# A change to a kernel

A Trainium2 kernel in raw Bass. Each change is traced through the code before it is run; then its result is given, and at the end why.

## The inputs

From the reference program:

~~~python
kernel_name = 'mk_gnn_preln_d2_gnn_r8_4cfd62'
~~~

The reference program's inputs, by name, type and shape:

~~~text
x: float32 [6250, 128]
src: int32 [200000]
dst: int32 [200000]
edge_attr_64: float32 [200000, 64]
edge_weight: float32 [200000]
L0_gnn_We1: float32 [64, 128]
L0_gnn_be1: float32 [128]
L0_gnn_We2: float32 [128, 128]
L0_gnn_be2: float32 [128]
L0_gnn_Wt: float32 [1, 128]
L0_gnn_bt: float32 [128]
L0_gnn_Wn1: float32 [256, 128]
L0_gnn_bn1: float32 [128]
L0_gnn_Wn2: float32 [128, 128]
L0_gnn_bn2: float32 [128]
L1_gnn_W1: float32 [128, 128]
L1_gnn_b1: float32 [128]
L1_gnn_W2: float32 [128, 128]
L1_gnn_b2: float32 [128]
~~~

## The kernel

This version passes the check below. Parts that the changes do not touch are left out, as marked.

~~~python
from contextlib import ExitStack
import concourse.bass as bass
from concourse import mybir
F32 = mybir.dt.float32
F32R = mybir.dt.float32r
BF16 = mybir.dt.bfloat16
F16 = mybir.dt.float16
I32 = mybir.dt.int32
ALU = mybir.AluOpType
ACT = mybir.ActivationFunctionType
AX = mybir.AxisListType
P = 128
D = 128
K_EDGE = 64
N_NODES = 6250
N_EDGES = 200000
EPS = 1e-5
NT = -(-N_NODES // P)
GT = 7
NG = NT // GT
N_PAD = NT * P
assert NG * GT == NT
TB = 4
BLK = TB * P
RING = 4
NPAIR = -(-N_EDGES // (2 * BLK * RING)) * RING
NBODY = NPAIR // RING
NB = 2 * NPAIR
NTILE = NB * TB
E_PAD = NTILE * P
W_LOG2 = 6
W = 1 << W_LOG2
ACC = N_PAD + W
NBP = 98
NBJ = NB // NBP
assert NBP * NBJ == NB
MAX_SWEEPS = N_PAD // W + 1
FULL_TILES = N_EDGES // P
TAIL = N_EDGES % P
assert TAIL in (0, 32, 64, 96)
CW = 10
CK = CW * NT
CB = 4
NCB = 28
NWIN = CB * NCB
C_NODES = NWIN * CW
assert CK <= 512 and NWIN <= P and NCB < NBODY
ROUND = 1.5 * 2.0 ** 23
VISIT = 512
assert VISIT > NB
NP3 = 3
ZK = NP3 * NP3
def gnn_program(nc, x, ea, ew, src, src_tiles, dst_tiles, dst_blocks, We1, be1, We2, be2, Wt, bt, Wn1, bn1, Wn2, bn2,
                W1, b1, W2, b2, out):
    ctx = ExitStack()
    with ctx:
        def sb(name, shape, dt=F32):
            return ctx.enter_context(nc.sbuf_tensor(name, shape, dt))
        def sem(name):
            return ctx.enter_context(nc.semaphore(name))
        def dram(name, shape, dt=F32):
            return nc.dram_tensor(name, shape, dt, kind="Internal").ap()
        table0 = dram("table0", (N_PAD, D))
        table1 = dram("table1", (N_PAD, D))
# ... lines 65 to 68 left out
        xs = sb("xs", [P, NT, D])
        nodes = sb("nodes", [P, NT, D])
# ... lines 71 to 73 left out
        half = sb("half", [P, NT])
        var = sb("var", [P, NT])
        rstd = sb("rstd", [P, NT])
        shift = sb("shift", [P, NT])
# ... lines 78 to 90 left out
        wt_f = sb("wt_f", [ZK, D])
        wt_p = sb("wt_p", [ZK, NP3, D], BF16)
# ... lines 93 to 95 left out
        EC = E_PAD // P
        sizes = [EC, NP3 * EC // 2, RING * BLK, RING * BLK, 2 * BLK]
        arena = sb("arena", [P, sum(sizes)])
        cuts = [sum(sizes[:i]) for i in range(len(sizes) + 1)]
        ew_f, ew_p, ea_s, ew_s, hid = (arena[:, a:b] for a, b in zip(cuts, cuts[1:]))
        ew_p = ew_p.bitcast(BF16).rearrange("p (i c) -> p i c", i=NP3)
# ... lines 102 to 104 left out
        src_t, src_b, key, rel_add = (arena[:, i * NTILE:(i + 1) * NTILE] for i in range(4))
        src_i = rel_add.bitcast(I32)
        c_sums = arena[:, 4 * NTILE:4 * NTILE + NT * CB * CW].rearrange("p (a n) -> p a n", a=NT)
        assert 4 * NTILE + NT * CB * CW <= sum(sizes)
# ... lines 109 to 121 left out
        win_off = sb("win_off", [P, NWIN])
        iota_b = sb("iota_b", [P, P], F16)
        iota_k = sb("iota_k", [P, CK], F16)
        zeros = sb("zeros", [1, CK], BF16)
        hot_src = sb("hot_src", [P, TB, P], BF16)
        hot_key = sb("hot_key", [P, TB, CK], BF16)
        rel = sb("rel", [P, NTILE])
        idx = sb("idx", [P, RING, 2 * TB], I32)
        rows = sb("rows", [P, RING, 2, TB, D])
        tw = sb("tw", [P, 2, BLK])
        ef = sb("ef", [P, 2, BLK])
        msg = sb("msg", [P, 2, TB, D])
        stage, stage2 = (a[:, :, :].rearrange("p q c -> p (q c)")[:, 0:GT * D].rearrange("p (t d) -> p t d", t=GT)
                         for a in (tw, ef))
        dst_b = rows[:, :, :, :, :].rearrange("p u q t d -> p (u q t d)")[0:NBP, 0:NBJ * BLK].bitcast(I32)\
            .rearrange("p (j c) -> p j c", j=NBJ)
        msg_flat = msg[:, :, :, :].rearrange("p q t d -> p (q t d)")
        meets, meets2 = msg_flat[:, 0:NB], msg_flat[:, NB:2 * NB]
        cand_row, span_row = meets[0:1, :], meets2[0:1, :].bitcast(I32)
        hot = sb("hot", [P, 2, TB, W], F32R)
        BANK = 512
        ps = ctx.enter_context(nc.psum_tensor("ps", [P, 8 * BANK], F32))
# ... lines 144 to 147 left out
        p_agg = ps[:, 7 * BANK:7 * BANK + 4 * W].rearrange("p (q s w) -> p q s w", q=2, s=2)
        p_iota = ps[:, 7 * BANK + 4 * W:7 * BANK + 5 * W]
        p_c = [ps[:, q * BANK:q * BANK + CK] for q in (0, 1)]
        p_cs = ps[:, 2 * BANK:2 * BANK + CB * CW]
        p_turn = ps[:, 0:GT * D].rearrange("p (t d) -> p t d", t=GT)
        p_prod = ps[:, 2 * BANK:2 * BANK + GT * D].rearrange("p (t d) -> p t d", t=GT)
        ident = sb("ident", [P, P])
# ... lines 155 to 177 left out
        table1_stored = sem("table1_stored")
        in_loaded = [sem(f"in_loaded{u}") for u in range(RING)]
        idx_loaded = [sem(f"idx_loaded{u}") for u in range(RING)]
        gathered = [[sem(f"gathered{u}{q}") for q in (0, 1)] for u in range(RING)]
        pairs_begun = sem("pairs_begun")
        slot_free = sem("slot_free")
# ... lines 184 to 194 left out
        hot_made = sem("hot_made")
# ... lines 196 to 205 left out
        normed1 = sem("normed1")
        staged1 = sem("staged1")
        turned1 = sem("turned1")
        acc1_made = sem("acc1_made")
        idx1_loaded = [sem(f"idx1_loaded{u}") for u in range(RING)]
        gathered1 = [[sem(f"gathered1{u}{q}") for q in (0, 1)] for u in range(RING)]
        slot1_free = sem("slot1_free")
        hot1_made = sem("hot1_made")
        acc1_added = sem("acc1_added")
# ... lines 215 to 218 left out
        c_hot = sem("c_hot")
        c_hot_free = sem("c_hot_free")
        c_built = sem("c_built")
        c_moved = sem("c_moved")
        c_done = sem("c_done")
        c_added = sem("c_added")
# ... lines 225 to 229 left out
        N_PARAMS = 16
        block = ctx.enter_context(nc.Block())
        def load_params(engine):
            return (engine.value_load(params[0:1, 0:1], min_val=1, max_val=MAX_SWEEPS),
                    engine.value_load(params[0:1, 1:2], min_val=0, max_val=NBODY - NCB - 1),
                    engine.value_load(params[0:1, 2:3], min_val=NCB + 1, max_val=MAX_SWEEPS * NBODY),
                    engine.value_load(params[0:1, 3:4], min_val=NCB + 1, max_val=NBODY))
        def body_at(start, b):
            return nc.s_assert_within(start + b, 0, NBODY - 1,
                                      skip_runtime_bounds_check_because="b ends at NBODY - start")
        def group(ap, g):
            return ap[:, bass.ds(g * GT, GT)]
        def acc_group(g, which=0):
            v = acc[:, which, 0:N_PAD].rearrange("f (p t) -> f t p", t=NT)
            return v[:, bass.ds(g * GT, GT), :]
        @block.sync
        def _(sp):
# ... lines 247 to 291 left out
            with sp.Fori(0, sweeps) as s:
                with sp.Fori(0, NBODY) as b:
                    for u in range(RING):
# ... lines 295 to 300 left out
                        sp.dma_start(ew_s[:, u, :, :], ew_v[:, bass.ds(pair, 1), :, :].rearrange("k a q c -> k (a q) c"))\
                          .then_inc(in_loaded[u], 16)
            sp.wait_ge(acc_added, sweeps * NB)
            sp.dma_start(src_i, src_tiles).then_inc(src_loaded, 16)
            sp.dma_start(count_n[:, :], acc[0:1, 1, 0:N_PAD].rearrange("a (p t) -> a p t", t=NT)).then_inc(counts_moved, 16)
            t1 = table1.rearrange("(p t) d -> p t d", t=NT)
            with sp.Fori(0, NG) as g:
                sp.wait_ge(normed1, g + 1)
                sp.dma_start(t1[:, bass.ds(g * GT, GT), :], nodes[:, bass.ds(g * GT, GT), :]).then_inc(table1_stored, 16)
# ... lines 310 to 326 left out
        def _(pool):
            pool.memset(ident[:, :], 0.0).then_inc(consts_made, 1)
            pool.memset(ones[:, :].bitcast(F32), 1.0).then_inc(consts_made, 1)
            pool.iota(iota_s[:, :], pattern=[[1, W]], base=0, channel_multiplier=0,
                      allow_small_or_imprecise_dtypes=True).then_inc(consts_made, 1)
            for to, pattern, base, step in ((iota_b, [[1, P]], 0, 0), (iota_k, [[1, CK]], 0, 0),
                                            (blk_up, [[1, NB]], 1, 0), (blk_down, [[-1, NB]], NB, 0),
                                            (win_low, [[0, 1]], 0, CW), (win_off, [[CK, NWIN]], 0, 0)):
                pool.iota(to[:, :], pattern=pattern, base=base, channel_multiplier=step,
                          allow_small_or_imprecise_dtypes=True).then_inc(consts_made, 1)
            pool.memset(zeros[:, :], 0.0).then_inc(consts_made, 1)
            pool.wait_ge(consts_made, 10)
            pool.affine_select(out=ident[:, :], in_=ident[:, :], compare_op=ALU.not_equal, fill=1.0,
                               base=0, pattern=[[-1, P]], channel_multiplier=1).then_inc(consts_made, 1)
            pool.wait_ge(sweeps_made, 1)
            sweeps, start, total, bodies = load_params(pool)
            def gathers(table, loaded, free, landed, times):
                with pool.Fori(0, times) as b:
                    for u in range(RING):
                        pool.wait_ge(free, b * RING + u + 1)
                        pool.wait_ge(loaded[u], b * 16 + 16)
                        pool.sem_inc(pairs_begun, 1)
                        for q in (0, 1):
                            for t in range(TB):
                                at = q * TB + t
                                pool.indirect_dma_start(
                                    rows[:, u, q, t, :], None, table,
                                    bass.IndirectOffsetOnAxis(ap=idx[:, u, at:at + 1], axis=0))\
                                    .then_inc(landed[u][q], 16)
            pool.wait_ge(table0_stored, 16 * NG)
            gathers(table0, idx_loaded, slot_free, gathered, sweeps * NBODY)
            pool.wait_ge(table1_stored, 16 * NG)
            gathers(table1, idx1_loaded, slot1_free, gathered1, total)
        @block.scalar
        def _(act):
            def root(which):
                act.wait_ge(var_made, which)
                act.activation(var[:, :], var[:, :], ACT.Sqrt).then_inc(root_made, 1)
# ... lines 365 to 377 left out
            def sigmoid(q, n):
                act.wait_ge(z_done, n)
                act.activation(tw[:, q, :], p_z, ACT.Sigmoid, bias=bt_c).then_inc(tw_made, 1)
            def hidden(q, n):
                act.wait_ge(hid_mm, n)
                act.activation(hid[:, q, :], p_hid[q], ACT.Relu, bias=be1_c).then_inc(hid_made, 1)
            def message(q, n):
                act.wait_ge(pre_made, n)
                m = msg[:, q, :, :].rearrange("p t d -> p (t d)")
                act.activation(m, m, ACT.Relu).then_inc(msg_made, 1)
            def pair_step(b, u, first):
                n = b * (2 * RING) + 2 * u
                if not first:
                    act.wait_ge(ef_made, n)
                sigmoid(0, n + 1)
                hidden(0, n + 1)
                if not first:
                    message(0, n - 1)
                hidden(1, n + 2)
                sigmoid(1, n + 2)
                if not first:
                    message(1, n)
# ... lines 400 to 406 left out
            message(1, sweeps * NB)
            act.wait_ge(acc_added, sweeps * NB)
            with act.Fori(0, NG) as g:
                act.wait_ge(upd_mm, g + 1)
                act.activation(stage, acc_group(g), ACT.Copy).then_inc(acc_staged, 1)
            root(2)
            act.wait_ge(stats_made, 2)
            with act.Fori(0, NG) as g:
                for u in range(GT):
                    t = g * GT + u
                    i = act.activation(nodes[:, bass.ds(t, 1), :].rearrange("p a d -> p (a d)"),
                                       xs[:, bass.ds(t, 1), :].rearrange("p a d -> p (a d)"), ACT.Relu,
                                       bias=shift[:, bass.ds(t, 1)], scale=rstd[:, bass.ds(t, 1)])
                i.then_inc(normed1, 1)
            c_to = c_sums.rearrange("p a (i n) -> p i n a", i=CB)
            with act.Fori(0, NCB) as k:
                act.wait_ge(c_done, k + 1)
                for i in range(CB):
                    act.wait_ge(c_built, k * CB + i + 1)
                    act.activation(c_to[:, i, :, :], p_c[i % 2].rearrange("p (n a) -> p n a", a=NT), ACT.Copy)\
                       .then_inc(c_moved, 1)
            with act.Fori(0, NG) as g:
                act.wait_ge(hid2_mm, g + 1)
                act.wait_ge(out_mm, g + 1)
                act.activation(stage, p_turn, ACT.Relu, bias=b1_c).then_inc(hid2_made, 1)
        @block.tensor
        def _(pe):
# ... lines 434 to 450 left out
            def weight_product(u, q):
                pe.matmul(p_z, wt9[:, :], ew_s[:, u, q, :], start=True, stop=True).then_inc(z_done, 1)
            def hidden_product(u, q):
                k = slice(q * K_EDGE, (q + 1) * K_EDGE)
                pe.matmul(p_hid[q], we1[k, :], ea_s[k, u, :], start=True, stop=True).then_inc(hid_mm, 1)
            def edge_product(q, n):
                pe.wait_ge(hid_made, n)
                pe.matmul(p_ef[q], we2[:, :], hid[:, q, :], start=True, stop=True).then_inc(ef_mm, 1)
            def message_product(q, n):
                pe.wait_ge(ef_made, n)
                for t in range(TB):
                    i = pe.matmul(p_pre[q][:, t * D:(t + 1) * D], ef[:, q, t * P:(t + 1) * P], wn1b[:, :],
                                  start=True, stop=True)
                i.then_inc(pre_mm, 1)
            def aggregate(n):
                pe.wait_ge(msg_made, n)
                pe.wait_ge(hot_made, n)
                for q in (0, 1):
                    for t in range(TB):
                        pe.matmul(p_agg[:, q, 0, :], msg[:, q, t, :], hot_f[:, q, t, :],
                                  start=(t == 0), stop=(t == TB - 1))
                    for t in range(TB):
                        i = pe.matmul(p_agg[:, q, 1, :], ones[:, :], hot[:, q, t, :],
                                      start=(t == 0), stop=(t == TB - 1))
                i.then_inc(agg_mm, 1)
# ... lines 476 to 504 left out
            with pe.Fori(0, NG) as g:
                pe.wait_ge(staged1, g + 1)
                pe.wait_ge(acc1_made, g + 1)
                for u in range(GT):
                    i = pe.transpose(p_turn[:, u, :], stage2[:, u, :], ident[:, :])
                i.then_inc(turned1, 1)
            pe.sem_inc(slot1_free, RING)
            pe.sem_inc(c_done, 1)
            def sum_rows(b, u):
                n = b * (2 * RING) + 2 * u
                pe.wait_ge(hot1_made, n + 2)
                for q in (0, 1):
                    pe.wait_ge(gathered1[u][q], b * (16 * TB) + 16 * TB)
                    for t in range(TB):
                        i = pe.matmul(p_agg[:, q, 0, :], rows[:, u, q, t, :], hot_f[:, q, t, :],
                                      start=(t == 0), stop=(t == TB - 1))
                i.then_inc(slot1_free, 1)
            tiles = pe.alloc_register("tiles")
            pe.reg_mov(tiles, 0)
            def count_window(k, i):
                entry = pe.value_load(win_row[0:1, bass.ds(k + i * NCB, 1)], min_val=0, max_val=VISIT * VISIT - 1)
                visits = nc.s_assert_within(entry // VISIT, 1, NB, skip_runtime_bounds_check_because="the entry's form")
                pe.wait_ge(c_moved, k * CB + i + 1)
                pe.matmul(p_c[i % 2], zeros[:, 0:P], zeros[:, :], start=True, stop=False, skip_group_check=True)
                with pe.Fori(0, visits):
                    used = pe.snap(tiles, min_val=0, max_val=NWIN * NTILE)
                    for t in range(TB):
                        pe.wait_ge(c_hot, used + (t + 1))
                        pe.matmul(p_c[i % 2], hot_src[:, t, :], hot_key[:, t, :], start=False, stop=True,
                                  skip_group_check=True).then_inc(c_hot_free, 1)
                    pe.reg_add(tiles, tiles, TB)
                pe.matmul(p_c[i % 2], zeros[:, 0:P], zeros[:, :], start=False, stop=True, skip_group_check=True)\
                  .then_inc(c_built, 1)
            pe.wait_ge(win_loaded, 16)
            pe.wait_ge(normed1, NG)
            with pe.Fori(0, NCB) as k:
                for i in range(CB):
                    count_window(k, i)
                    sum_rows(k, i)
                pe.wait_ge(c_moved, k * CB + CB + 2)
                pe.wait_ge(c_added, k + 1)
                for a in range(NT):
                    i = pe.matmul(p_cs, nodes[:, a, :], c_sums[:, a, :], start=(a == 0), stop=(a == NT - 1))
                i.then_inc(c_done, 1)
            with pe.Fori(NCB, total) as b:
                for u in range(RING):
                    sum_rows(b, u)
            pe.wait_ge(acc1_added, total * (2 * RING))
            pe.sem_inc(out_mm, 1)
            with pe.Fori(0, NG) as g:
# ... lines 555 to 564 left out
        def _(dve):
            step = [0]
            def chain(instruction):
                step[0] += 1
                return instruction.then_inc(dve_chain, 1)
            def settle():
                dve.wait_ge(dve_chain, step[0])
# ... lines 572 to 574 left out
            chain(dve.tensor_reduce(least[:, :], dst_b, AX.X, ALU.min))
            dve.tensor_reduce(great[:, :], dst_b, AX.X, ALU.max).then_inc(base_made, 2)
            dve.wait_ge(ew_loaded, 16)
            dve.wait_ge(params_loaded, 16 * N_PARAMS)
            for whole, parts in ((ew_f, ew_p), (wt_f[:, :], wt_p[:, :, :])):
                for i in range(NP3):
                    last = dve.tensor_copy(parts[:, i, :], whole)
                    if i < NP3 - 1:
                        chain(last)
                        settle()
                        chain(dve.tensor_tensor(whole, whole, parts[:, i, :], ALU.subtract))
                        settle()
                last.then_inc(ew_split, 1)
            def layer_norm_scales(which):
                m_even, s_even, m_odd, s_odd = (stats[:, :, i] for i in (1, 2, 4, 5))
                chain(dve.tensor_tensor(mean[:, :], m_even, m_odd, ALU.add))
                chain(dve.tensor_tensor(half[:, :], m_even, m_odd, ALU.subtract))
                chain(dve.tensor_tensor(var[:, :], s_even, s_odd, ALU.add))
                settle()
                chain(dve.tensor_scalar(mean[:, :], mean[:, :], 0.5, None, ALU.mult))
                chain(dve.tensor_scalar(half[:, :], half[:, :], 0.5, None, ALU.mult))
                settle()
                chain(dve.tensor_tensor(half[:, :], half[:, :], half[:, :], ALU.mult))
                settle()
                chain(dve.scalar_tensor_tensor(out=var[:, :], in0=var[:, :], scalar=1.0 / D, in1=half[:, :],
                                               op0=ALU.mult, op1=ALU.add))
                settle()
                dve.tensor_scalar(var[:, :], var[:, :], EPS, None, ALU.add).then_inc(var_made, 1)
                dve.wait_ge(root_made, which)
                chain(dve.reciprocal(rstd[:, :], var[:, :]))
                settle()
                dve.scalar_tensor_tensor(out=shift[:, :], in0=mean[:, :], scalar=-1.0, in1=rstd[:, :],
                                         op0=ALU.mult, op1=ALU.mult).then_inc(stats_made, 1)
# ... lines 608 to 673 left out
            def first_windows():
                chain(dve.tensor_copy(base_now[:, :], base_all[0:1, :]))
                chain(dve.tensor_tensor(rel[:, :].rearrange("p (n t) -> p n t", t=TB),
                                        dst_t[:, :].rearrange("p (n t) -> p n t", t=TB),
                                        base_all[:, :].rearrange("p (n a) -> p n a", a=1).to_broadcast([P, NB, TB]),
                                        ALU.subtract))
                settle()
                chain(dve.memset(rel[:, FULL_TILES + (TAIL > 0):NTILE], -float(2 * N_PAD)))
                if TAIL:
                    chain(dve.memset(rel[TAIL:P, FULL_TILES:FULL_TILES + 1], -float(2 * N_PAD)))
                settle()
            def next_windows(done, n):
                dve.tensor_scalar(rel[:, :], rel[:, :], float(W), None, ALU.subtract).then_inc(done, 1)
                dve.tensor_scalar(base_now[:, :], base_now[:, :], W, N_PAD, ALU.add, ALU.min).then_inc(done, 1)
                dve.wait_ge(done, n * 2 + 2)
                dve.sem_inc(windows_moved, 1)
            iota_t = p_iota.rearrange("p (a w) -> p a w", a=1).to_broadcast([P, TB, W])
            def one_hot(b, u, q):
                at = b * (RING * 2 * TB) + (2 * u + q) * TB
                r = rel[:, bass.ds(at, TB)].rearrange("p (t a) -> p t a", a=1).to_broadcast([P, TB, W])
                return dve.tensor_tensor(hot[:, q, :, :], iota_t, r, ALU.is_equal)
            first_windows()
            dve.sem_inc(slot_free, RING)
            def window_base(blk):
                return dve.value_load(base_now[0:1, bass.ds(blk, 1)], min_val=0, max_val=N_PAD)
            def add_sums(total, blk, pairs):
                starts = [window_base(blk + q) for q in (0, 1)]
                dve.wait_ge(agg_mm, pairs)
                for q, at in enumerate(starts):
                    to = acc[:, :, bass.ds(at, W)]
                    dve.wait_ge(acc_added, total + q)
                    dve.tensor_tensor(to, p_agg[:, q, :, :], to, ALU.add).then_inc(acc_added, 1)
            def pair_step(s, b, u, first):
                total = s * NB + b * (2 * RING) + 2 * u
                for q in (0, 1):
                    dve.wait_ge(ef_mm, total + q + 1)
                    dve.wait_ge(tw_made, total + q + 1)
                    dve.scalar_tensor_tensor(out=ef[:, q, :], in0=p_ef[q], scalar=be2_c, in1=tw[:, q, :],
                                             op0=ALU.add, op1=ALU.mult).then_inc(ef_made, 1)
                if not first:
                    add_sums(total - 2, b * (2 * RING) + 2 * u - 2, s * NPAIR + b * RING + u)
                for q in (0, 1):
                    one_hot(b, u, q).then_inc(hot_made, 1)
                for q in (0, 1):
                    dve.wait_ge(pre_mm, total + q + 1)
                    dve.wait_ge(gathered[u][q], (s * NBODY + b) * (16 * TB) + 16 * TB)
                    dve.tensor_tensor(msg[:, q, :, :].rearrange("p t d -> p (t d)"), p_pre[q],
                                      rows[:, u, q, :, :].rearrange("p t d -> p (t d)"), ALU.add)\
# ... lines 722 to 736 left out
            with dve.Fori(0, NG) as g:
# ... lines 738 to 749 left out
                i.then_inc(x1_stats, 1)
            dve.wait_ge(x1_stats, NG)
            layer_norm_scales(2)
            dve.sem_inc(acc1_made, 1)
            with dve.Fori(0, NG) as g:
                dve.wait_ge(normed1, g + 1)
                dve.tensor_copy(stage2, group(nodes, g)).then_inc(staged1, 1)
                dve.wait_ge(turned1, g + 1)
                dve.tensor_copy(acc_group(g), p_turn).then_inc(acc1_made, 1)
            first_windows()
            dve.wait_ge(acc1_made, NG + 1)
            def add_sums1(batches, total, blk, pairs):
                starts = [window_base(blk + q) for q in (0, 1)]
                dve.wait_ge(c_added, batches)
                dve.wait_ge(slot1_free, pairs + RING)
                for q, at in enumerate(starts):
                    to = acc[:, 0, bass.ds(at, W)]
                    dve.wait_ge(acc1_added, total + q)
                    dve.tensor_tensor(to, p_agg[:, q, 0, :], to, ALU.add).then_inc(acc1_added, 1)
            def pair_step1(n, b, u, batches):
                for q in (0, 1):
                    one_hot(b, u, q).then_inc(hot1_made, 1)
                add_sums1(batches, n * (2 * RING) + 2 * u, b * (2 * RING) + 2 * u, n * RING + u + 1)
# ... lines 773 to 792 left out
            tiles = dve.alloc_register("tiles")
            dve.reg_mov(tiles, 0)
            def window_hots(k, i):
                win = k + i * NCB
                entry = dve.value_load(win_row[0:1, bass.ds(win, 1)], min_val=0, max_val=VISIT * VISIT - 1)
                first = entry % VISIT
                visits = nc.s_assert_within(entry // VISIT, 1, NB, skip_runtime_bounds_check_because="the entry's form")
                with dve.Fori(0, visits) as v:
                    blk = nc.s_assert_within(first + v, 0, NB - 1,
                                             skip_runtime_bounds_check_because="the last block is below NB")
                    made = dve.snap(tiles, min_val=0, max_val=NWIN * NTILE)
                    for t in range(TB):
                        at = blk * TB + t
                        dve.wait_ge(c_hot_free, made + (t + 1))
                        dve.tensor_scalar(hot_src[:, t, :], iota_b[:, :], src_b[:, bass.ds(at, 1)], None, ALU.is_equal)
                        dve.tensor_scalar(hot_key[:, t, :], iota_k[:, :], win_off[:, bass.ds(win, 1)],
                                          key[:, bass.ds(at, 1)], ALU.add, ALU.is_equal).then_inc(c_hot, 1)
                    dve.reg_add(tiles, tiles, TB)
            dve.wait_ge(win_loaded, 16)
            dve.sem_inc(c_hot_free, TB)
# ... lines 813 to 815 left out
            with dve.Fori(0, NCB) as k:
                at = body_at(start, k)
                for i in range(CB):
                    window_hots(k, i)
                    pair_step1(k, at, i, k + 1)
                dve.wait_ge(c_done, k + 2)
                dve.wait_ge(acc1_added, k * (2 * RING) + 2 * RING)
                to = acc_c[:, bass.ds(k, 1), :, :].rearrange("p a i n -> p (a i) n")
                dve.tensor_tensor(to, p_cs.rearrange("p (i n) -> p i n", i=CB), to, ALU.add).then_inc(c_added, 1)
            with dve.Fori(NCB, bodies) as b:
                for u in range(RING):
                    pair_step1(b, body_at(start, b), u, NCB + 1)
            with dve.If(sweeps > 1):
                body = dve.alloc_register("body")
                dve.reg_mov(body, bodies)
                with dve.Fori(1, sweeps) as s:
                    done = dve.snap(body, min_val=0, max_val=MAX_SWEEPS * NBODY)
                    dve.wait_ge(acc1_added, done * (2 * RING))
                    next_windows(rel1_made, s - 1)
                    with dve.Fori(0, bodies) as b:
                        done = dve.snap(body, min_val=0, max_val=MAX_SWEEPS * NBODY)
                        for u in range(RING):
                            pair_step1(done, body_at(start, b), u, NCB + 1)
# ... lines 839 to 848 left out
def kernel(x, src, dst, edge_attr_64, edge_weight, **w):
# ... lines 850 to 873 left out
    args = {k: nc.dram_tensor(f"in_{k}", a.shape, mybir.dt.from_np(a.dtype), kind="ExternalInput").ap()
            for k, a in arrays.items()}
    out = nc.dram_tensor("out", (P, NT * D), F32, kind="ExternalOutput").ap()
# ... lines 877 to 880 left out
~~~

## The check

Each version is built for the chip and then run in the instruction-level simulator with its race detector on. The run must end, and the outputs must be finite and agree with the reference within bounds. A version can fail by a data race, a semaphore race, a deadlock, NaN or inf, wrong values, a read of memory that it has not written, or a refusal by the build. The simulator fills memory that was never written with NaN and refuses most reads of bytes that still belong to an earlier tile.

## Change 1, to the kernel above

~~~diff
--- before.py
+++ after.py
@@ -40,6 +40,7 @@
 assert TAIL in (0, 32, 64, 96)
 CW = 10
 CK = CW * NT
+CHB = 2
 CB = 4
 NCB = 28
 NWIN = CB * NCB
@@ -61,7 +62,7 @@
         def dram(name, shape, dt=F32):
             return nc.dram_tensor(name, shape, dt, kind="Internal").ap()
         table0 = dram("table0", (N_PAD, D))
-        table1 = dram("table1", (N_PAD, D))
+        table1 = dram("table1", (N_PAD, NP3 * D), BF16)
         ew_rows = dram("ew_rows", (ZK, E_PAD), BF16)
         base_d = dram("base_d", (NB,), I32)
         great_d = dram("great_d", (NB,), I32)
@@ -94,18 +95,25 @@
         ones = sb("ones", [P, P], F32R)
         iota_s = sb("iota_s", [P, W])
         EC = E_PAD // P
+        CROW = CB * CW
+        HOT = CHB * TB * (P + CK) // 2
         sizes = [EC, NP3 * EC // 2, RING * BLK, RING * BLK, 2 * BLK]
-        arena = sb("arena", [P, sum(sizes)])
+        arena = sb("arena", [P, max(sum(sizes), 2 * NTILE + 2 * NT * CROW + HOT)])
         cuts = [sum(sizes[:i]) for i in range(len(sizes) + 1)]
         ew_f, ew_p, ea_s, ew_s, hid = (arena[:, a:b] for a, b in zip(cuts, cuts[1:]))
         ew_p = ew_p.bitcast(BF16).rearrange("p (i c) -> p i c", i=NP3)
         ea_s = ea_s.rearrange("p (u c) -> p u c", u=RING)
         ew_s = ew_s[0:ZK, :].bitcast(BF16).rearrange("p (u q c) -> p u q c", u=RING, q=2)
         hid = hid.rearrange("p (q c) -> p q c", q=2)
-        src_t, src_b, key, rel_add = (arena[:, i * NTILE:(i + 1) * NTILE] for i in range(4))
+        src_b, key, src_t, rel_add = (arena[:, i * NTILE:(i + 1) * NTILE] for i in range(4))
         src_i = rel_add.bitcast(I32)
-        c_sums = arena[:, 4 * NTILE:4 * NTILE + NT * CB * CW].rearrange("p (a n) -> p a n", a=NT)
-        assert 4 * NTILE + NT * CB * CW <= sum(sizes)
+        at = 2 * NTILE
+        c_sums = [arena[:, at + j * NT * CROW:at + (j + 1) * NT * CROW].rearrange("p (a n) -> p a n", a=NT) for j in (0, 1)]
+        at += 2 * NT * CROW
+        hot_src = arena[:, at:at + CHB * TB * P // 2].bitcast(BF16).rearrange("p (h t c) -> p h t c", h=CHB, t=TB)
+        at += CHB * TB * P // 2
+        hot_key = arena[:, at:at + CHB * TB * CK // 2].bitcast(BF16).rearrange("p (h t c) -> p h t c", h=CHB, t=TB)
+        c_rows = sb("c_rows", [CROW, D])
         dst_t = sb("dst_t", [P, NTILE], I32)
         least = sb("least", [NBP, NBJ], I32)
         great = sb("great", [NBP, NBJ], I32)
@@ -123,22 +131,26 @@
         iota_b = sb("iota_b", [P, P], F16)
         iota_k = sb("iota_k", [P, CK], F16)
         zeros = sb("zeros", [1, CK], BF16)
-        hot_src = sb("hot_src", [P, TB, P], BF16)
-        hot_key = sb("hot_key", [P, TB, CK], BF16)
         rel = sb("rel", [P, NTILE])
         idx = sb("idx", [P, RING, 2 * TB], I32)
-        rows = sb("rows", [P, RING, 2, TB, D])
-        tw = sb("tw", [P, 2, BLK])
+        RROW = RING * 2 * TB * D
+        big = sb("big", [P, RROW * NP3 // 2])
+        assert RROW * NP3 // 2 == RROW + 2 * TB * D + 2 * BLK
+        rows = big[:, 0:RROW].rearrange("p (u q t d) -> p u q t d", u=RING, q=2, t=TB)
+        msg_flat = big[:, RROW:RROW + 2 * TB * D]
+        msg = msg_flat.rearrange("p (q t d) -> p q t d", q=2, t=TB)
+        tw = big[:, RROW + 2 * TB * D:RROW + 2 * TB * D + 2 * BLK].rearrange("p (q c) -> p q c", q=2)
+        rows1 = big[:, :].bitcast(BF16).rearrange("p (u q t i d) -> p u q t i d", u=RING, q=2, t=TB, i=NP3)
+        parts = big[:, 0:2 * GT * D * NP3 // 2].bitcast(BF16).rearrange("p (s t i d) -> p s t i d", s=2, t=GT, i=NP3)
+        left = big[:, GT * D * NP3:GT * D * NP3 + GT * D].rearrange("p (t d) -> p t d", t=GT)
         ef = sb("ef", [P, 2, BLK])
-        msg = sb("msg", [P, 2, TB, D])
-        stage, stage2 = (a[:, :, :].rearrange("p q c -> p (q c)")[:, 0:GT * D].rearrange("p (t d) -> p t d", t=GT)
-                         for a in (tw, ef))
-        dst_b = rows[:, :, :, :, :].rearrange("p u q t d -> p (u q t d)")[0:NBP, 0:NBJ * BLK].bitcast(I32)\
-            .rearrange("p (j c) -> p j c", j=NBJ)
-        msg_flat = msg[:, :, :, :].rearrange("p q t d -> p (q t d)")
+        stage, stage2 = (a.rearrange("p q c -> p (q c)")[:, 0:GT * D].rearrange("p (t d) -> p t d", t=GT)
+                         for a in (tw, ef[:, :, :]))
+        dst_b = big[0:NBP, 0:NBJ * BLK].bitcast(I32).rearrange("p (j c) -> p j c", j=NBJ)
         meets, meets2 = msg_flat[:, 0:NB], msg_flat[:, NB:2 * NB]
         cand_row, span_row = meets[0:1, :], meets2[0:1, :].bitcast(I32)
         hot = sb("hot", [P, 2, TB, W], F32R)
+        hot1 = sb("hot1", [P, 2, TB, W], BF16)
         BANK = 512
         ps = ctx.enter_context(nc.psum_tensor("ps", [P, 8 * BANK], F32))
         p_hid = [ps[:, q * BANK:(q + 1) * BANK] for q in (0, 1)]
@@ -148,7 +160,8 @@
         p_agg = ps[:, 7 * BANK:7 * BANK + 4 * W].rearrange("p (q s w) -> p q s w", q=2, s=2)
         p_iota = ps[:, 7 * BANK + 4 * W:7 * BANK + 5 * W]
         p_c = [ps[:, q * BANK:q * BANK + CK] for q in (0, 1)]
-        p_cs = ps[:, 2 * BANK:2 * BANK + CB * CW]
+        p_cs = ps[0:CROW, 2 * BANK:2 * BANK + D]
+        p_cst = ps[:, 3 * BANK:3 * BANK + CROW]
         p_turn = ps[:, 0:GT * D].rearrange("p (t d) -> p t d", t=GT)
         p_prod = ps[:, 2 * BANK:2 * BANK + GT * D].rearrange("p (t d) -> p t d", t=GT)
         ident = sb("ident", [P, P])
@@ -175,7 +188,7 @@
         nodes_made = sem("nodes_made")
         xh_made = sem("xh_made")
         table0_stored = sem("table0_stored")
-        table1_stored = sem("table1_stored")
+        table1_stored = [sem(f"table1_stored{s}") for s in (0, 1)]
         in_loaded = [sem(f"in_loaded{u}") for u in range(RING)]
         idx_loaded = [sem(f"idx_loaded{u}") for u in range(RING)]
         gathered = [[sem(f"gathered{u}{q}") for q in (0, 1)] for u in range(RING)]
@@ -218,9 +231,15 @@
         src_loaded = sem("src_loaded")
         c_hot = sem("c_hot")
         c_hot_free = sem("c_hot_free")
+        visits_begun = sem("visits_begun")
         c_built = sem("c_built")
         c_moved = sem("c_moved")
         c_done = sem("c_done")
+        c_staged = sem("c_staged")
+        c_turned = sem("c_turned")
+        parts_first = sem("parts_first")
+        parts_chain = sem("parts_chain")
+        parts_made = sem("parts_made")
         c_added = sem("c_added")
         hid2_mm = sem("hid2_mm")
         hid2_made = sem("hid2_made")
@@ -304,9 +323,10 @@
             sp.dma_start(src_i, src_tiles).then_inc(src_loaded, 16)
             sp.dma_start(count_n[:, :], acc[0:1, 1, 0:N_PAD].rearrange("a (p t) -> a p t", t=NT)).then_inc(counts_moved, 16)
             t1 = table1.rearrange("(p t) d -> p t d", t=NT)
-            with sp.Fori(0, NG) as g:
-                sp.wait_ge(normed1, g + 1)
-                sp.dma_start(t1[:, bass.ds(g * GT, GT), :], nodes[:, bass.ds(g * GT, GT), :]).then_inc(table1_stored, 16)
+            for g in range(NG):
+                sp.wait_ge(parts_made, g + 1)
+                sp.dma_start(t1[:, g * GT:(g + 1) * GT, :], parts[:, g % 2].rearrange("p t i d -> p t (i d)"))\
+                  .then_inc(table1_stored[g % 2], 16)
             body = sp.alloc_register("body")
             sp.reg_mov(body, 0)
             with sp.Fori(0, sweeps) as s:
@@ -340,7 +360,7 @@
                                base=0, pattern=[[-1, P]], channel_multiplier=1).then_inc(consts_made, 1)
             pool.wait_ge(sweeps_made, 1)
             sweeps, start, total, bodies = load_params(pool)
-            def gathers(table, loaded, free, landed, times):
+            def gathers(table, to, loaded, free, landed, times):
                 with pool.Fori(0, times) as b:
                     for u in range(RING):
                         pool.wait_ge(free, b * RING + u + 1)
@@ -350,13 +370,19 @@
                             for t in range(TB):
                                 at = q * TB + t
                                 pool.indirect_dma_start(
-                                    rows[:, u, q, t, :], None, table,
+                                    to(u, q, t), None, table,
                                     bass.IndirectOffsetOnAxis(ap=idx[:, u, at:at + 1], axis=0))\
                                     .then_inc(landed[u][q], 16)
             pool.wait_ge(table0_stored, 16 * NG)
-            gathers(table0, idx_loaded, slot_free, gathered, sweeps * NBODY)
-            pool.wait_ge(table1_stored, 16 * NG)
-            gathers(table1, idx1_loaded, slot1_free, gathered1, total)
+            gathers(table0, lambda u, q, t: rows[:, u, q, t, :], idx_loaded, slot_free, gathered, sweeps * NBODY)
+            for g in range(NG):
+                pool.wait_ge(normed1, g + 1)
+                if g:
+                    pool.wait_ge(turned1, g)
+                pool.tensor_copy(stage2, nodes[:, g * GT:(g + 1) * GT, :]).then_inc(staged1, 1)
+            for s in (0, 1):
+                pool.wait_ge(table1_stored[s], 16 * ((NG + 1 - s) // 2))
+            gathers(table1, lambda u, q, t: rows1[:, u, q, t].rearrange("p i d -> p (i d)"), idx1_loaded, slot1_free, gathered1, total)
         @block.scalar
         def _(act):
             def root(which):
@@ -411,20 +437,38 @@
                 act.activation(stage, acc_group(g), ACT.Copy).then_inc(acc_staged, 1)
             root(2)
             act.wait_ge(stats_made, 2)
-            with act.Fori(0, NG) as g:
+            for g in range(NG):
                 for u in range(GT):
                     t = g * GT + u
-                    i = act.activation(nodes[:, bass.ds(t, 1), :].rearrange("p a d -> p (a d)"),
-                                       xs[:, bass.ds(t, 1), :].rearrange("p a d -> p (a d)"), ACT.Relu,
-                                       bias=shift[:, bass.ds(t, 1)], scale=rstd[:, bass.ds(t, 1)])
+                    i = act.activation(nodes[:, t, :],
+                                       xs[:, t, :], ACT.Relu,
+                                       bias=shift[:, t:t + 1], scale=rstd[:, t:t + 1])
                 i.then_inc(normed1, 1)
-            c_to = c_sums.rearrange("p a (i n) -> p i n a", i=CB)
-            with act.Fori(0, NCB) as k:
-                act.wait_ge(c_done, k + 1)
-                for i in range(CB):
+                act.wait_ge(normed1, g + 1)
+                if g >= 2:
+                    act.wait_ge(table1_stored[g % 2], 16 * (g // 2))
+                act.activation(parts[:, g % 2, :, 0, :], nodes[:, g * GT:(g + 1) * GT, :], ACT.Copy).then_inc(parts_first, 1)
+            def move_windows(k, half, windows):
+                for i in windows:
                     act.wait_ge(c_built, k * CB + i + 1)
-                    act.activation(c_to[:, i, :, :], p_c[i % 2].rearrange("p (n a) -> p n a", a=NT), ACT.Copy)\
-                       .then_inc(c_moved, 1)
+                    act.activation(c_sums[half].rearrange("p a (i n) -> p i n a", i=CB)[:, i, :, :],
+                                   p_c[i % 2].rearrange("p (n a) -> p n a", a=NT), ACT.Copy).then_inc(c_moved, 1)
+            def move_rows(batches):
+                act.wait_ge(c_done, batches + 1)
+                act.activation(c_rows[:, :], p_cs, ACT.Copy).then_inc(c_staged, 1)
+            move_windows(0, 0, range(CB))
+            with act.Fori(0, (NCB - 2) // 2) as kk:
+                for j in (0, 1):
+                    k = kk * 2 + (1 + j)
+                    act.wait_ge(c_done, k)
+                    move_windows(k, (1 + j) % 2, range(CB - 1))
+                    move_rows(k)
+                    move_windows(k, (1 + j) % 2, [CB - 1])
+            act.wait_ge(c_done, NCB - 1)
+            move_windows(NCB - 1, (NCB - 1) % 2, range(CB - 1))
+            move_rows(NCB - 1)
+            move_windows(NCB - 1, (NCB - 1) % 2, [CB - 1])
+            move_rows(NCB)
             with act.Fori(0, NG) as g:
                 act.wait_ge(hid2_mm, g + 1)
                 act.wait_ge(out_mm, g + 1)
@@ -510,42 +554,69 @@
                 i.then_inc(turned1, 1)
             pe.sem_inc(slot1_free, RING)
             pe.sem_inc(c_done, 1)
+            pe.sem_inc(c_staged, 1)
             def sum_rows(b, u):
                 n = b * (2 * RING) + 2 * u
                 pe.wait_ge(hot1_made, n + 2)
                 for q in (0, 1):
                     pe.wait_ge(gathered1[u][q], b * (16 * TB) + 16 * TB)
                     for t in range(TB):
-                        i = pe.matmul(p_agg[:, q, 0, :], rows[:, u, q, t, :], hot_f[:, q, t, :],
-                                      start=(t == 0), stop=(t == TB - 1))
+                        for p in range(NP3):
+                            i = pe.matmul(p_agg[:, q, 0, :], rows1[:, u, q, t, p, :], hot1[:, q, t, :],
+                                          start=(t == 0 and p == 0), stop=(t == TB - 1 and p == NP3 - 1))
                 i.then_inc(slot1_free, 1)
-            tiles = pe.alloc_register("tiles")
-            pe.reg_mov(tiles, 0)
+            seen = pe.alloc_register("seen")
+            pe.reg_mov(seen, 0)
             def count_window(k, i):
                 entry = pe.value_load(win_row[0:1, bass.ds(k + i * NCB, 1)], min_val=0, max_val=VISIT * VISIT - 1)
                 visits = nc.s_assert_within(entry // VISIT, 1, NB, skip_runtime_bounds_check_because="the entry's form")
                 pe.wait_ge(c_moved, k * CB + i + 1)
                 pe.matmul(p_c[i % 2], zeros[:, 0:P], zeros[:, :], start=True, stop=False, skip_group_check=True)
                 with pe.Fori(0, visits):
-                    used = pe.snap(tiles, min_val=0, max_val=NWIN * NTILE)
+                    used = pe.snap(seen, min_val=0, max_val=NWIN * NB)
+                    pe.wait_ge(c_hot, used + 1)
+                    pe.sem_inc(visits_begun, 1)
+                    h = used % CHB
                     for t in range(TB):
-                        pe.wait_ge(c_hot, used + (t + 1))
-                        pe.matmul(p_c[i % 2], hot_src[:, t, :], hot_key[:, t, :], start=False, stop=True,
-                                  skip_group_check=True).then_inc(c_hot_free, 1)
-                    pe.reg_add(tiles, tiles, TB)
+                        m = pe.matmul(p_c[i % 2], hot_src[:, bass.ds(h, 1), t, :].rearrange("p a c -> p (a c)"),
+                                      hot_key[:, bass.ds(h, 1), t, :].rearrange("p a c -> p (a c)"),
+                                      start=False, stop=True, skip_group_check=True)
+                    m.then_inc(c_hot_free, 1)
+                    pe.reg_add(seen, seen, 1)
                 pe.matmul(p_c[i % 2], zeros[:, 0:P], zeros[:, :], start=False, stop=True, skip_group_check=True)\
                   .then_inc(c_built, 1)
+            cuts = [NT * i // (CB - 1) for i in range(CB)]
+            def row_sums(batches, half, i):
+                if i == 0:
+                    pe.wait_ge(c_moved, batches * CB + 2)
+                    pe.wait_ge(c_staged, batches)
+                for a in range(cuts[i], cuts[i + 1]):
+                    m = pe.matmul(p_cs, c_sums[half][:, a, :], nodes[:, a, :], start=(a == 0), stop=(a == NT - 1))
+                if i == CB - 2:
+                    m.then_inc(c_done, 1)
+            def turn_rows(batches):
+                pe.wait_ge(c_staged, batches + 1)
+                pe.wait_ge(c_added, batches)
+                pe.sem_inc(visits_begun, 1)
+                pe.transpose(p_cst, c_rows[:, :], ident[0:CROW, 0:CROW]).then_inc(c_turned, 1)
             pe.wait_ge(win_loaded, 16)
             pe.wait_ge(normed1, NG)
-            with pe.Fori(0, NCB) as k:
+            def batch(k, half, first):
                 for i in range(CB):
+                    sum_rows(k, i)
+                    if i == CB - 1 and not first:
+                        turn_rows(k)
                     count_window(k, i)
-                    sum_rows(k, i)
-                pe.wait_ge(c_moved, k * CB + CB + 2)
-                pe.wait_ge(c_added, k + 1)
-                for a in range(NT):
-                    i = pe.matmul(p_cs, nodes[:, a, :], c_sums[:, a, :], start=(a == 0), stop=(a == NT - 1))
-                i.then_inc(c_done, 1)
+                    if i < CB - 1 and not first:
+                        row_sums(k, 1 - half, i)
+            batch(0, 0, True)
+            with pe.Fori(0, (NCB - 2) // 2) as kk:
+                for j in (0, 1):
+                    batch(kk * 2 + (1 + j), (1 + j) % 2, False)
+            batch(NCB - 1, (NCB - 1) % 2, False)
+            for i in range(CB - 1):
+                row_sums(NCB, (NCB - 1) % 2, i)
+            turn_rows(NCB)
             with pe.Fori(NCB, total) as b:
                 for u in range(RING):
                     sum_rows(b, u)
@@ -576,13 +647,13 @@
             dve.tensor_reduce(great[:, :], dst_b, AX.X, ALU.max).then_inc(base_made, 2)
             dve.wait_ge(ew_loaded, 16)
             dve.wait_ge(params_loaded, 16 * N_PARAMS)
-            for whole, parts in ((ew_f, ew_p), (wt_f[:, :], wt_p[:, :, :])):
+            for whole, pieces in ((ew_f, ew_p), (wt_f[:, :], wt_p[:, :, :])):
                 for i in range(NP3):
-                    last = dve.tensor_copy(parts[:, i, :], whole)
+                    last = dve.tensor_copy(pieces[:, i, :], whole)
                     if i < NP3 - 1:
                         chain(last)
                         settle()
-                        chain(dve.tensor_tensor(whole, whole, parts[:, i, :], ALU.subtract))
+                        chain(dve.tensor_tensor(whole, whole, pieces[:, i, :], ALU.subtract))
                         settle()
                 last.then_inc(ew_split, 1)
             def layer_norm_scales(which):
@@ -688,10 +759,10 @@
                 dve.wait_ge(done, n * 2 + 2)
                 dve.sem_inc(windows_moved, 1)
             iota_t = p_iota.rearrange("p (a w) -> p a w", a=1).to_broadcast([P, TB, W])
-            def one_hot(b, u, q):
+            def one_hot(to, b, u, q):
                 at = b * (RING * 2 * TB) + (2 * u + q) * TB
                 r = rel[:, bass.ds(at, TB)].rearrange("p (t a) -> p t a", a=1).to_broadcast([P, TB, W])
-                return dve.tensor_tensor(hot[:, q, :, :], iota_t, r, ALU.is_equal)
+                return dve.tensor_tensor(to[:, q, :, :], iota_t, r, ALU.is_equal)
             first_windows()
             dve.sem_inc(slot_free, RING)
             def window_base(blk):
@@ -713,7 +784,7 @@
                 if not first:
                     add_sums(total - 2, b * (2 * RING) + 2 * u - 2, s * NPAIR + b * RING + u)
                 for q in (0, 1):
-                    one_hot(b, u, q).then_inc(hot_made, 1)
+                    one_hot(hot, b, u, q).then_inc(hot_made, 1)
                 for q in (0, 1):
                     dve.wait_ge(pre_mm, total + q + 1)
                     dve.wait_ge(gathered[u][q], (s * NBODY + b) * (16 * TB) + 16 * TB)
@@ -751,9 +822,17 @@
             dve.wait_ge(x1_stats, NG)
             layer_norm_scales(2)
             dve.sem_inc(acc1_made, 1)
-            with dve.Fori(0, NG) as g:
-                dve.wait_ge(normed1, g + 1)
-                dve.tensor_copy(stage2, group(nodes, g)).then_inc(staged1, 1)
+            for g in range(NG):
+                dve.wait_ge(parts_first, g + 1)
+                if g:
+                    dve.wait_ge(parts_made, g)
+                dve.tensor_tensor(left, nodes[:, g * GT:(g + 1) * GT, :], parts[:, g % 2, :, 0, :], ALU.subtract)\
+                   .then_inc(parts_chain, 1)
+                dve.wait_ge(parts_chain, 2 * g + 1)
+                dve.tensor_copy(parts[:, g % 2, :, 1, :], left).then_inc(parts_chain, 1)
+                dve.wait_ge(parts_chain, 2 * g + 2)
+                dve.tensor_tensor(parts[:, g % 2, :, 2, :], left, parts[:, g % 2, :, 1, :], ALU.subtract)\
+                   .then_inc(parts_made, 1)
                 dve.wait_ge(turned1, g + 1)
                 dve.tensor_copy(acc_group(g), p_turn).then_inc(acc1_made, 1)
             first_windows()
@@ -766,9 +845,10 @@
                     to = acc[:, 0, bass.ds(at, W)]
                     dve.wait_ge(acc1_added, total + q)
                     dve.tensor_tensor(to, p_agg[:, q, 0, :], to, ALU.add).then_inc(acc1_added, 1)
-            def pair_step1(n, b, u, batches):
+            def pair_hots(b, u):
                 for q in (0, 1):
-                    one_hot(b, u, q).then_inc(hot1_made, 1)
+                    one_hot(hot1, b, u, q).then_inc(hot1_made, 1)
+            def pair_sums(n, b, u, batches):
                 add_sums1(batches, n * (2 * RING) + 2 * u, b * (2 * RING) + 2 * u, n * RING + u + 1)
             dve.wait_ge(src_loaded, 16)
             chain(dve.tensor_scalar(src_b, src_i, 1.0 / NT, 0.5 / NT - 0.5, ALU.mult, ALU.add))
@@ -790,8 +870,8 @@
             if TAIL:
                 chain(dve.memset(key[TAIL:P, FULL_TILES:FULL_TILES + 1], -1.0))
             settle()
-            tiles = dve.alloc_register("tiles")
-            dve.reg_mov(tiles, 0)
+            seen = dve.alloc_register("seen")
+            dve.reg_mov(seen, 0)
             def window_hots(k, i):
                 win = k + i * NCB
                 entry = dve.value_load(win_row[0:1, bass.ds(win, 1)], min_val=0, max_val=VISIT * VISIT - 1)
@@ -800,31 +880,45 @@
                 with dve.Fori(0, visits) as v:
                     blk = nc.s_assert_within(first + v, 0, NB - 1,
                                              skip_runtime_bounds_check_because="the last block is below NB")
-                    made = dve.snap(tiles, min_val=0, max_val=NWIN * NTILE)
+                    made = dve.snap(seen, min_val=0, max_val=NWIN * NB)
+                    dve.wait_ge(c_hot_free, made + 1)
+                    h = made % CHB
                     for t in range(TB):
                         at = blk * TB + t
-                        dve.wait_ge(c_hot_free, made + (t + 1))
-                        dve.tensor_scalar(hot_src[:, t, :], iota_b[:, :], src_b[:, bass.ds(at, 1)], None, ALU.is_equal)
-                        dve.tensor_scalar(hot_key[:, t, :], iota_k[:, :], win_off[:, bass.ds(win, 1)],
-                                          key[:, bass.ds(at, 1)], ALU.add, ALU.is_equal).then_inc(c_hot, 1)
-                    dve.reg_add(tiles, tiles, TB)
+                        dve.tensor_scalar(hot_src[:, bass.ds(h, 1), t, :].rearrange("p a c -> p (a c)"), iota_b[:, :],
+                                          src_b[:, bass.ds(at, 1)], None, ALU.is_equal)
+                        m = dve.tensor_scalar(hot_key[:, bass.ds(h, 1), t, :].rearrange("p a c -> p (a c)"), iota_k[:, :],
+                                              win_off[:, bass.ds(win, 1)], key[:, bass.ds(at, 1)],
+                                              ALU.add, ALU.is_equal)
+                    m.then_inc(c_hot, 1)
+                    dve.reg_add(seen, seen, 1)
             dve.wait_ge(win_loaded, 16)
-            dve.sem_inc(c_hot_free, TB)
+            dve.sem_inc(c_hot_free, CHB)
             dve.sem_inc(c_moved, 2)
             dve.sem_inc(c_added, 1)
             acc_c = acc[:, 0, 0:C_NODES].rearrange("p (i k n) -> p k i n", k=NCB, n=CW)
-            with dve.Fori(0, NCB) as k:
+            def add_rows(batches):
+                dve.wait_ge(c_turned, batches)
+                to = acc_c[:, bass.ds(batches - 1, 1), :, :].rearrange("p a i n -> p (a i) n")
+                dve.tensor_tensor(to, p_cst.rearrange("p (i n) -> p i n", i=CB), to, ALU.add).then_inc(c_added, 1)
+            def batch(k, first):
                 at = body_at(start, k)
                 for i in range(CB):
+                    pair_hots(at, i)
                     window_hots(k, i)
-                    pair_step1(k, at, i, k + 1)
-                dve.wait_ge(c_done, k + 2)
-                dve.wait_ge(acc1_added, k * (2 * RING) + 2 * RING)
-                to = acc_c[:, bass.ds(k, 1), :, :].rearrange("p a i n -> p (a i) n")
-                dve.tensor_tensor(to, p_cs.rearrange("p (i n) -> p i n", i=CB), to, ALU.add).then_inc(c_added, 1)
+                    pair_sums(k, at, i, 1 if first else k)
+                if not first:
+                    dve.wait_ge(acc1_added, k * (2 * RING) + 2 * RING)
+                    add_rows(k)
+            batch(0, True)
+            with dve.Fori(1, NCB) as k:
+                batch(k, False)
+            dve.wait_ge(acc1_added, NCB * (2 * RING))
+            add_rows(NCB)
             with dve.Fori(NCB, bodies) as b:
                 for u in range(RING):
-                    pair_step1(b, body_at(start, b), u, NCB + 1)
+                    pair_hots(body_at(start, b), u)
+                    pair_sums(b, body_at(start, b), u, NCB + 1)
             with dve.If(sweeps > 1):
                 body = dve.alloc_register("body")
                 dve.reg_mov(body, bodies)
@@ -835,7 +929,8 @@
                     with dve.Fori(0, bodies) as b:
                         done = dve.snap(body, min_val=0, max_val=MAX_SWEEPS * NBODY)
                         for u in range(RING):
-                            pair_step1(done, body_at(start, b), u, NCB + 1)
+                            pair_hots(body_at(start, b), u)
+                            pair_sums(done, body_at(start, b), u, NCB + 1)
                         dve.reg_add(body, body, 1)
             dve.sem_inc(hid2_made, 1)
             dve.sem_inc(out_made, 1)
~~~

### Trace

1. The hunks, in order.
 - Constant CHB=2. table1 becomes (N_PAD, 384) BF16.
 - arena is resized and re-cut: src_b, key, src_t, rel_add, two c_sums halves, hot_src, hot_key. c_rows and hot1 are new.
 - rows, msg and tw become views of `big`, beside rows1, parts and left.
 - p_cs turns to [40,128] in bank 2; p_cst is new in bank 3.
 - table1_stored is split in two. New semaphores: visits_begun, c_staged, c_turned, parts_first, parts_chain, parts_made.
 - SP stores parts. Pool fills stage2 and gathers into rows1. ACT writes piece 0 and has a new batch order with move_rows.
 - PE: sum_rows over 3 pieces, count_window per visit, row_sums, turn_rows, batch.
 - DVE: pieces 1 and 2, pair_hots/pair_sums, per-visit hots, add_rows.

2. Numbers: NT=49, NG=7, NB=392, NTILE=1568, NBODY=49, CK=490, CROW=40. HOT = 2·4·618/2 = 2472. sizes sum to 9040; the new need is 3136+3920+2472 = 9528, so arena grows 1952 B. c_rows adds 512 B and hot1 1024 B. The removed hot tiles return 1024+3920 = 4944 B. RROW=4096 and big = 6144 = 4096+1024+1024, so the assert holds and that storage is unchanged. SBUF use shrinks.

3. Arena overlaps: src_b 0–1568, key 1568–3136, c_sums 3136–5096 and 5096–7056, hot_src 7056–7568, hot_key 7568–9528. src_t (3136–4704) and rel_add (4704–6272) lie under c_sums. Can ACT overwrite them while DVE still derives key? ACT waits `c_built`, which follows PE's `c_hot` wait, which follows DVE's settle() after key. Ordered. hot_src lies over ew_s, and hot_key over ew_s and hid; their PE reads end before the acc_added total. The middle of the key derivation is left out and is not judged.

4. `big` in the table1 phase. parts take 0–2688, left 2688–3584, stage (in tw) 5120–6016. rows1 covers everything, msg and tw included. Could a gather land on parts while a store reads it? Pool waits table1_stored[0] ≥ 64 (groups 0,2,4,6) and [1] ≥ 48 (1,3,5): all seven stores landed. left's last read precedes parts_made 7, hence store 6. The final ACT write of stage waits out_mm, which PE raises after `acc1_added, total * (2 * RING)`. meets also lies in msg; its users are left out, so nothing is claimed there.

5. The slots of parts. g=0: ACT writes piece 0, DVE waits parts_first 1, makes left (chain 1), piece 1 (chain 2), piece 2 (parts_made 1), SP stores. g=2: ACT waits table1_stored[0] ≥ 16, so store 0 has finished. g=6: it waits 48, stores 0,2,4. Each slot's semaphore has one DMA in flight, which meets the DMA page's warning about shared semaphores. DVE reaches left for g after `parts_made, g`. ACT waits normed1 before reading nodes, which covers same-engine visibility.

6. stage2 now comes from Pool. It is SBUF, so the engine is legal. For g≥1 Pool waits turned1 g, so PE has read the previous copy. PE waits staged1 g+1 and acc1_made g+1; DVE supplies one at the start and one per p_turn copy. Is there a cycle? Pool needs only normed1 and turned1; DVE's piece work needs ACT; ACT's store wait needs older groups. None.

7. Visits. c_hot_free starts at 2. DVE visit 0 waits 1, visit 1 waits 2, visit 2 waits 3, meaning PE finished visit 0 on slot 0. PE waits c_hot used+1 and reads h=used%2. One increment on the fourth matmul suffices: the Trainium skill's TensorE page says matmuls complete in program order. DVE's single c_hot on its last op rests on that queue being strict FIFO. The first PE increment follows a c_hot that follows DVE's sem_inc, so no mixed wait arises. h stays in 0..1.

8. PE batch order. Batch 0: c_moved starts at 2; window n waits n+1, so move n−2 is done and p_c[i%2] is free. Batch 1: row_sums(1) reads half 0, waits c_moved ≥ 6 (four moves) and c_staged ≥ 1 (PE's own). cuts=[0,16,32,49] cover all 49 tiles; c_done becomes 2. ACT for batch 1 waits c_done ≥ 1, moves windows 0–2, then move_rows(1) waits c_done ≥ 2, giving c_staged 2. turn_rows(1) needs c_staged 2 and c_added 1: met.

9. Does ACT block PE there? count_window(1,3) needs c_moved ≥ 8, six moves, and ACT has already done seven by then. turn_rows precedes it but needs only move_rows(1). For k=2, ACT overwrites half 0 after c_done ≥ 2, so row_sums(1) has read it. Last trip: loops give k=1..26, then 27; row_sums(28) reads half 1, waits c_moved ≥ 114 (112 moves), c_done becomes 29, move_rows(28) waits 29, c_staged 29, c_turned 28. All match.

10. c_rows reuse: move_rows(k) waits c_done k+1, raised after transpose k−1 on PE. p_cs reuse: row_sums(k+1) waits c_staged k+1, that is, move_rows(k) done. p_cst reuse: turn_rows(k) waits c_added k, that is, add_rows(k−1) done.

11. DVE trips. Batch k: pair_hots raises hot1_made, PE sums, DVE makes hots, pair_sums waits c_added ≥ k; after add_rows(k−1) it is 1+(k−1)=k. add_rows(k) waits c_turned k, raised between sum_rows(k,3) and count_window(k,3), neither needing add_rows(k). Batch 0 asks 1. The tail asks 29: 1+28. With the `acc1_added` waits ahead of add_rows, the acc read-modify-writes are ordered both ways.

12. Bank 7 holds p_agg and p_iota. With PE summing while DVE works, can they collide? The PSUM page makes simultaneous access an error. Both pair_hots precede the sum by `hot1_made, n + 2`; during it window_hots reads SBUF only; pair_sums waits slot1_free pairs+RING before reading, and the next hots follow. hot1 is rewritten only after that wait too. Banks 0/1, 2 and 3 change hands by c_moved/c_built, c_done/c_staged and c_turned/c_added.

13. Accumulation: row_sums leaves bank 2 open across matmuls in banks 0, 1 and 7; `start` clears bits only in its own bank, so the sum survives. How the group check treats that across the inner loop is not printed.

14. Operands and values: [P,40] by [P,128] gives [40,128]; the transpose by a 40×40 identity gives [128,40], matching acc_c. The bf16 pieces rebuild the fp32 nodes closely; hot1 holds 0 and 1, so the sums keep precision. rows1 slots are 384 wide, as table1's rows.

15. No fault follows from the printed lines. The riskiest access is the rows1 gather over parts and left, closed by `pool.wait_ge(table1_stored[s], 16 * ((NG + 1 - s) // 2))`. The remaining doubt lies in left-out uses of msg and in builder checks. The forecast is a pass.

Verdict before the run: it passes the check (chance of passing: 82 in 100).

### Result

The version passed the check.

## Why change 1 passed

A near version failed with a semaphore race:

~~~text
SemaphoreRace: SP (I-257) increments semaphore 129:table1_stored from 48 to 64 and is not ordered after Activation (I-1028)'s wait for it >= 48, which can be met by SP (I-255) (incremented it to 48) and also by this update: on hardware the wait may pass after either.
~~~

From that version to this one:

~~~diff
--- before.py
+++ after.py
@@ -189,5 +189,5 @@
         xh_made = sem("xh_made")
         table0_stored = sem("table0_stored")
-        table1_stored = sem("table1_stored")
+        table1_stored = [sem(f"table1_stored{s}") for s in (0, 1)]
         in_loaded = [sem(f"in_loaded{u}") for u in range(RING)]
         idx_loaded = [sem(f"idx_loaded{u}") for u in range(RING)]
@@ -324,9 +324,8 @@
             sp.dma_start(count_n[:, :], acc[0:1, 1, 0:N_PAD].rearrange("a (p t) -> a p t", t=NT)).then_inc(counts_moved, 16)
             t1 = table1.rearrange("(p t) d -> p t d", t=NT)
-            sp.sem_inc(table1_stored, 2 * 16)
             for g in range(NG):
                 sp.wait_ge(parts_made, g + 1)
                 sp.dma_start(t1[:, g * GT:(g + 1) * GT, :], parts[:, g % 2].rearrange("p t i d -> p t (i d)"))\
-                  .then_inc(table1_stored, 16)
+                  .then_inc(table1_stored[g % 2], 16)
             body = sp.alloc_register("body")
             sp.reg_mov(body, 0)
@@ -382,5 +381,6 @@
                     pool.wait_ge(turned1, g)
                 pool.tensor_copy(stage2, nodes[:, g * GT:(g + 1) * GT, :]).then_inc(staged1, 1)
-            pool.wait_ge(table1_stored, 16 * (NG + 2))
+            for s in (0, 1):
+                pool.wait_ge(table1_stored[s], 16 * ((NG + 1 - s) // 2))
             gathers(table1, lambda u, q, t: rows1[:, u, q, t].rearrange("p i d -> p (i d)"), idx1_loaded, slot1_free, gathered1, total)
         @block.scalar
@@ -446,5 +446,6 @@
                 i.then_inc(normed1, 1)
                 act.wait_ge(normed1, g + 1)
-                act.wait_ge(table1_stored, 16 * (g + 1))
+                if g >= 2:
+                    act.wait_ge(table1_stored[g % 2], 16 * (g // 2))
                 act.activation(parts[:, g % 2, :, 0, :], nodes[:, g * GT:(g + 1) * GT, :], ACT.Copy).then_inc(parts_first, 1)
             def move_windows(k, half, windows):
~~~

The easiest place to break was the reuse of the two `parts` slots between ACT, DVE and SP's stores. Seven stores go out, and ACT may refill a slot only after the store that read it has landed. The near version counted all stores on one `table1_stored`, seeded with 32, and ACT waited `16 * (g + 1)`. At g=2 that is 48, meant for store 0 (32 to 48). But SP waits only `parts_made, g + 1` before store 1, so store 1 may be in flight beside store 0. Its increment, 48 to 64 in the message, is not ordered after ACT's wait and can also satisfy it. The instruction ids most likely are stores 0 and 1.

The message states the rule; the DMA page gives the ground: two DMAs in flight on one semaphore can fill the count before the earlier one has landed.

Here `.then_inc(table1_stored[g % 2], 16)` gives each slot its own count. ACT waits `16 * (g // 2)` from g=2. Store g, the next on that semaphore after store g-2, needs `parts_made` g+1, which needs `parts_first` g+1, which follows ACT's wait at g. So each wait has one possible source. Pool waits 64 and 48, covering four and three stores.

On a chip. No chip run of this version is shown, and a pass in the simulator leaves that open.

The trace in hindsight. The forecast was right. Step 5 decided it: one store in flight per slot semaphore, by way of ACT's wait and `parts_made`. Step 4 has the right totals, 64 and 48.

Step 7 holds: DVE's seed of 2 precedes every PE increment by way of `c_hot`, and PE's own increments come in program order, so a later one cannot meet a wait before the earlier ones have arrived.

Step 13 left the group check open, and step 15 the builder checks and the unseen uses of `msg`; the simulator pass settles these for the check only. Step 3 rests partly on the left-out key derivation.

To carry over. When DMA stores from a two-slot buffer release the slots, check that no other store's increment can meet a slot's wait; one semaphore per slot, with the next store ordered after the wait, achieves that.
